# A change to a kernel

A Trainium2 kernel in raw Bass for eight cores. Each change is traced through the code before it is run; then its result is given, and at the end why.

## The inputs

From the reference program:

~~~python
kernel_name = 'mk_adj_resnorm_d1_adj_r2_9a4e15'
_drawn_inputs = setup_inputs
def setup_inputs(seed: int=0):
    np.random.seed(seed)
    _w = jnp.asarray
    def _rec_inputs():
        import jax
        import jax.numpy as jnp
        _gk = jax.random.key(seed)
        x = 7.22e-05 + 1 * jax.random.normal(jax.random.fold_in(_gk, 1), (128, 128, 512), jnp.float32)
        _a = jax.random.bernoulli(jax.random.fold_in(_gk, 2), 0.03125, (128, 128, 128))
        _a = jnp.logical_or(_a, jnp.eye(128, dtype=bool))
        adj = _a.astype(jnp.int32)
        return (x, adj)
    x, adj = _rec_inputs()
    def _L0_gnn_setup():
        import jax, jax.numpy as jnp
        import numpy as np
        import math
        D_MODEL = 512
        N_HEADS = 16
        D_HEAD = D_MODEL // N_HEADS
        B, S = (4, 1024)
        key = jax.random.key(seed)
        ks = jax.random.split(key, 10)
        x = jax.random.normal(ks[0], (B, S, D_MODEL), dtype=jnp.float32)
        mask = jax.random.randint(ks[1], (B, S, S), 0, 2, dtype=jnp.int32)
        eye = jnp.eye(S, dtype=jnp.int32)[None]
        mask = jnp.maximum(mask, eye)
        std = 1.0 / math.sqrt(D_MODEL)
        Wq = jax.random.normal(ks[2], (D_MODEL, D_MODEL), dtype=jnp.float32) * std
        Wk = jax.random.normal(ks[3], (D_MODEL, D_MODEL), dtype=jnp.float32) * std
        Wv = jax.random.normal(ks[4], (D_MODEL, D_MODEL), dtype=jnp.float32) * std
        Wo = jax.random.normal(ks[5], (D_MODEL, D_MODEL), dtype=jnp.float32) * std
        bq = jnp.zeros((D_MODEL,), dtype=jnp.float32)
        bk = jnp.zeros((D_MODEL,), dtype=jnp.float32)
        bv = jnp.zeros((D_MODEL,), dtype=jnp.float32)
        bo = jnp.zeros((D_MODEL,), dtype=jnp.float32)
        return {'x': x, 'mask': mask, 'Wq': Wq, 'bq': bq, 'Wk': Wk, 'bk': bk, 'Wv': Wv, 'bv': bv, 'Wo': Wo, 'bo': bo}
    _L0_gnn_all = _L0_gnn_setup()
    _L0_gnn_in = {k: v for k, v in _L0_gnn_all.items() if k in ('Wq', 'bq', 'Wk', 'bk', 'Wv', 'bv', 'Wo', 'bo')}
    del _L0_gnn_all
    return {'x': x, 'adj': adj, 'L0_gnn_Wq': _L0_gnn_in['Wq'], 'L0_gnn_bq': _L0_gnn_in['bq'], 'L0_gnn_Wk': _L0_gnn_in['Wk'], 'L0_gnn_bk': _L0_gnn_in['bk'], 'L0_gnn_Wv': _L0_gnn_in['Wv'], 'L0_gnn_bv': _L0_gnn_in['bv'], 'L0_gnn_Wo': _L0_gnn_in['Wo'], 'L0_gnn_bo': _L0_gnn_in['bo']}
def setup_inputs(seed=0):
    import zlib
    import numpy as np
    out = dict(_drawn_inputs(seed))
    spreads = {'L0_gnn_bq': (0.0, 0.1),
     'L0_gnn_bk': (0.0, 0.1),
     'L0_gnn_bv': (0.0, 0.1),
     'L0_gnn_bo': (0.0, 0.1)}
    factors = {}
    for name, (base, spread) in spreads.items():
        noise = np.random.default_rng([zlib.crc32(name.encode()), seed]).standard_normal(out[name].shape)
        drawn = base * np.exp(spread * noise) if base else spread * noise
        out[name] = jnp.asarray(drawn.astype(out[name].dtype))
    for name, factor in factors.items():
        out[name] = (out[name] * factor).astype(out[name].dtype)
    return out
~~~

## The kernel

This version passes the check below. Lines that stand in the diff are not repeated here, as marked.

~~~python
from contextlib import ExitStack
import concourse.bass as bass
import numpy as np
from concourse import mybir
ALU = mybir.AluOpType
ACT = mybir.ActivationFunctionType
F32 = mybir.dt.float32
F32R = mybir.dt.float32r
I32 = mybir.dt.int32
AX_X = mybir.AxisListType.X
NCORES = 8
P = 128
GB = 4
# ... lines 14 to 20 stand in the diff
    HC = H // KC
    TOK = GB * S
    NG = NB // GB
    SCALE = float(DH) ** -0.5
    assert S == P and KC == GB == HC == 4 and NB % GB == 0 and NG >= 2 and NG % 2 == 0
    NU = NG * KC
    K, Q, V, O = range(4)
    A, B = range(2)
    ROW_SLOTS = 6
    V_SLOTS = 7
# ... lines 31 to 37 stand in the diff
        def bank(name, shape):
            return ctx.enter_context(nc.psum_tensor(name, shape, F32))
        def sem(name):
            return ctx.enter_context(nc.semaphore(name))
# ... lines 42 to 47 stand in the diff
        q_all = sb("q_all", [P, 2, TOK])
        v = sb("v", [P, V_SLOTS, D])
        probs = [sb(f"probs{i}", [P, H, S]) for i in range(2)]
        probsT = sb("probsT", [P, H, S])
        oT_hi = sb("oT_hi", [P, OT_SLOTS, TOK], F32R)
        oT_lo = sb("oT_lo", [P, OT_SLOTS, TOK], F32R)
        rows = sb("rows", [P, ROW_SLOTS, D])
# ... lines 55 to 64 stand in the diff
        inv_sum = sb("inv_sum", [P, 2, H])
        moments = sb("moments", [P, GB, 6])
        mean_var = sb("mean_var", [P, GB, 2])
        var_eps = sb("var_eps", [P, GB])
        rstd = sb("rstd", [P, GB])
        minus_half = sb("minus_half", [P, 1])
        eps = sb("eps", [P, 1])
        scores = bank("scores", [P, HC, GB * S])
        pT_bank = [bank(f"pT_bank{i}", [P, HC * S]) for i in range(2)]
        kq_bank = bank("kq_bank", [P, TOK])
# ... lines 75 to 88 stand in the diff
        q_done, q_ready = sem("q_done"), sem("q_ready")
        scores_done, masked, max_ready = sem("scores_done"), sem("masked"), sem("max_ready")
        exp_ready, inv_ready, probs_ready = sem("exp_ready"), sem("inv_ready"), sem("probs_ready")
        pT_done, pT_ready = sem("pT_done"), sem("pT_ready")
        mask_ready, v_done, v_ready = sem("mask_ready"), sem("v_done"), sem("v_ready")
        o_done, o_hi_ready, o_lo_ready = sem("o_done"), sem("o_hi_ready"), sem("o_lo_ready")
        y_done, bo_added, y_added = sem("y_done"), sem("bo_added"), sem("y_added")
# ... lines 96 to 105 stand in the diff
            return rows[:, c, :] if g == 1 else x_raw[:, c % 2, :]
        def v_batch(u, slot):
            r = u % KC
            if u < 2:
                b = 2 * u + slot
            elif r == 3:
                b = u + 2 + slot
            elif (r, slot) in ((0, A), (2, B)):
                b = u + 3 - r // 2
            else:
                return None
            return b if b < NB else None
        def o_batch(u, slot):
            r = u % KC
            if u >= KC and (r == 1 or (r, slot) in ((0, B), (2, A))):
                return u - 4 + (r == 2 or (r, slot) == (1, B))
            return None
        def o_batches(u):
            return [o_batch(u, slot) for slot in (A, B) if o_batch(u, slot) is not None]
        def o_bank(b, slot=None):
            if b < FINAL:
                return pT_bank[slot][:]
            return kq_bank[:] if b == FINAL else scores[:, b - FINAL - 1, :]
        def oT_cells(u):
            return oT_hi[:, u % OT_SLOTS, :], oT_lo[:, u % OT_SLOTS, :]
        def ot_bank(half):
            return scores[:, HC - 1, :] if half == 1 else oy_bank[:]
        def ot_cols(half):
            return slice(0, TOK) if half is None else slice(half * TOK // 2, (half + 1) * TOK // 2)
        def qk_bank(u, which):
            return oy_bank if (u, which) == (0, Q) else kq_bank
        def row_slot(b):
            return b % ROW_SLOTS
        def row_uses(b):
            return b // ROW_SLOTS + 1
        def row_cells(b):
            return rows[:, row_slot(b), :]
        def heads(i):
            return slice(HC * i, HC * (i + 1))
        def upto(eng, semaphore, count):
            if count > 0:
                eng.wait_ge(semaphore, count)
        def splits_x(u):
            r, g = u % KC, (u + 5) // KC
            if not 2 <= g < NG or r not in (0, 3):
                return []
            return [(g, c) for c in ((0, 1) if r == 3 else (2, 3))]
        block = ctx.enter_context(nc.Block())
        @block.sync
# ... lines 155 to 163 stand in the diff
            def load_adj(b):
# ... lines 165 to 208 stand in the diff
            load_x(2, 1)
            for u in range(3, NU):
                if u >= KC and u + 4 < NB:
                    load_adj(u + 4)
                for b in o_batches(u - 1):
                    store(b)
                for g, c in splits_x(u):
                    if c < 2:
                        load_x(g, c + 2)
                    elif g + 1 < NG:
                        load_x(g + 1, c - 2)
                if u + 1 < NB:
                    load_rows(u + 1)
            for b in range(FINAL, NB):
                store(b)
            for slot in range(ROW_SLOTS):
# ... lines 225 to 230 stand in the diff
                                        xT_hi[g % 2][:, c, :].bitcast(F32),
                                        ALU.subtract).then_inc(xT_lo_ready, 1)
            def mask(b):
                g, i = divmod(b, GB)
                pool.wait_ge(adj_loaded[i], 16 * (g + 1))
                upto(pool, masked, KC * KC * (g - 1))
                nc.gpsimd.tensor_scalar(mask_add[:, g % 2, i, :], adj_in[:, i, :], 0.0, MASKED,
                                        ALU.is_equal, ALU.mult).then_inc(mask_ready, 1)
            def add_bo(b):
                if b == 0:
                    pool.wait_ge(bo_loaded, 16)
                pool.wait_ge(rows_loaded[row_slot(b)], 16 * row_uses(b))
                nc.gpsimd.tensor_tensor(row_cells(b), row_cells(b), bo_all[:],
                                        ALU.add).then_inc(bo_added, 1)
            def inverse_deviation(b):
                cell = slice(b % GB, b % GB + 1)
                pool.wait_ge(mean_ready, b + 1)
                nc.gpsimd.tensor_tensor(var_eps[:, cell], mean_var[:, b % GB, 1:2], eps[:],
                                        ALU.add).then_inc(var_ready, 1)
                pool.wait_ge(var_ready, b + 1)
                nc.gpsimd.tensor_tensor(rstd[:, cell], var_eps[:, cell], minus_half[:],
                                        ALU.pow).then_inc(rstd_ready, 1)
            nc.gpsimd.memset(ident[:], 0.0).then_inc(cleared, 1)
            pool.wait_ge(cleared, 1)
            nc.gpsimd.affine_select(out=ident[:], in_=ident[:], compare_op=ALU.not_equal, fill=1.0, base=0,
                                    pattern=[[-1, P]], channel_multiplier=1).then_inc(ident_ready, 1)
            nc.gpsimd.memset(minus_half[:], -0.5).then_inc(cleared, 1)
            nc.gpsimd.memset(eps[:], EPS).then_inc(cleared, 1)
# ... lines 259 to 275 stand in the diff
                    add_bo(u + 1)
            for b in range(FINAL, NB):
                inverse_deviation(b)
        @block.scalar
# ... lines 280 to 287 stand in the diff
                nc.scalar.activation(xT_hi[g % 2][:, c, :], x_staged(g, c), ACT.Copy).then_inc(xT_hi_ready, 1)
            def k_out(u):
                c = u % KC
# ... lines 291 to 297 stand in the diff
                for h in range(HC * i, HC * (i + 1)):
                    last = nc.scalar.activation(probs[two][:, h, :], probs[two][:, h, :], ACT.Exp,
                                                bias=neg_max[:, two, h:h + 1],
                                                accum_out=exp_sum[:, two, h:h + 1])
                last.then_inc(exp_ready, 1)
            def probsT_out(u, i):
                act.wait_ge(pT_done, GB * u + i + 1)
                if u == 0:
                    act.wait_ge(xT_lo_first, KC)
                upto(act, o_done, u)
                nc.scalar.activation(probsT[:, heads(i), :].rearrange("p h q -> p (h q)"), pT_bank[i % 2][:],
                                     ACT.Copy).then_inc(pT_ready, 1)
            def oT_high(u, half=None):
# ... lines 311 to 357 stand in the diff
                exps(u, 1)
# ... lines 359 to 370 stand in the diff
            exps(LAST, 3)
            for i in range(GB):
                probsT_out(LAST, i)
            oT_high(LAST, 0)
            oT_high(LAST, 1)
        @block.vector
# ... lines 377 to 389 stand in the diff
                                        xT_hi[g % 2][:, c, :].bitcast(F32),
                                        ALU.subtract).then_inc(xT_lo_first, 1)
            def q_out(u):
# ... lines 393 to 400 stand in the diff
                    dve.wait_ge(mask_ready, GB * g + i + 1)
                dve.wait_ge(scores_done, u + 1)
                if (u, i) == (0, 0):
                    dve.wait_ge(w_lo_ready[K], 2)
                    dve.wait_ge(w_lo_ready[Q], 2)
                if (u, i) == (1, 0):
                    dve.wait_ge(w_lo_ready[V], KC)
                upto(dve, pT_done, GB * (u - 2) + i + 1)
                nc.vector.tensor_tensor(probs[u % 2][:, heads(i), :],
                                        scores[:, :, i * S:(i + 1) * S],
                                        mask_add[:, g % 2, i, :].unsqueeze(1).broadcast_to([P, HC, S]),
                                        ALU.add).then_inc(masked, 1)
            def maxima(u, i):
                two = u % 2
                dve.wait_ge(masked, GB * u + i + 1)
                nc.vector.tensor_reduce(neg_max[:, two, heads(i)], probs[two][:, heads(i), :], axis=AX_X,
                                        op=ALU.max, negate=True).then_inc(max_ready, 1)
            def masked_maxima(u, i):
                masked_scores(u, i)
                masked_scores(u, i + 1)
                maxima(u, i)
                maxima(u, i + 1)
            def normalise(u, i):
                two = u % 2
                dve.wait_ge(exp_ready, GB * u + i + 1)
                nc.vector.reciprocal(inv_sum[:, two, heads(i)], exp_sum[:, two, heads(i)]).then_inc(inv_ready, 1)
                dve.wait_ge(inv_ready, GB * u + i + 1)
                nc.vector.tensor_tensor(probs[two][:, heads(i), :], probs[two][:, heads(i), :],
                                        inv_sum[:, two, heads(i)].unsqueeze(2).broadcast_to([P, HC, S]),
                                        ALU.mult).then_inc(probs_ready, 1)
            def oT_low(u, half=None):
# ... lines 432 to 444 stand in the diff
                nc.vector.tensor_tensor(row_cells(b), o_bank(b, slot), row_cells(b),
                                        ALU.add).then_inc(y_added, 1)
            def moments_of(b):
                dve.wait_ge(y_added, b + 1)
                nc.vector.bn_stats(moments[:, b % GB, :], row_cells(b)).then_inc(moments_ready, 1)
            def mean_and_variance(b):
                dve.wait_ge(moments_ready, b + 1)
                nc.vector.bn_aggr(mean_var[:, b % GB, :], moments[:, b % GB, :]).then_inc(mean_ready, 1)
            def result(b):
                cell = b % GB
                dve.wait_ge(rstd_ready, b + 1)
                nc.vector.tensor_scalar(row_cells(b), row_cells(b), mean_var[:, cell, 0:1],
                                        rstd[:, cell:cell + 1], ALU.subtract, ALU.mult).then_inc(normed, 1)
            def evict(u, slot):
                if v_batch(u, slot) is not None:
                    v_out(v_batch(u, slot), slot)
# ... lines 461 to 504 stand in the diff
                    evict(u - 1, B)
                for b in o_batches(u - 1):
                    moments_of(b)
                    mean_and_variance(b)
                for b in o_batches(u - 1):
                    result(b)
                masked_maxima(u, 0)
                masked_maxima(u, 2)
                q_out(u + 1)
                oT_low(u - 1)
# ... lines 515 to 533 stand in the diff
                residual(b)
                moments_of(b)
                mean_and_variance(b)
                if b > FINAL:
                    result(b - 1)
            result(NB - 1)
        @block.tensor
        def _(pe):
            def three_passes(dst, left, right, ready=None, chunks=range(KC)):
                for c in chunks:
                    if ready is not None:
                        ready(c)
                    for a, b in ((0, 0), (0, 1), (1, 0)):
                        last = nc.tensor.matmul(dst, left[a](c), right[b](c), start=(c == 0 and a == b),
# ... lines 548 to 568 stand in the diff
                elif u > 1:
                    pe.wait_ge(q_ready, u)
                project(u, K, k_done)
            def q_of(u):
                if u > 0:
                    pe.wait_ge(k_ready, u + 1)
                project(u, Q, q_done)
            def v_of(b, u, slot):
                g, cols = b // GB, slice(b % GB * S, (b % GB + 1) * S)
                upto(pe, pT_ready, GB * (u - 1) + 3 + slot)
                def ready(c):
                    if b == 0:
                        pe.wait_ge(w_lo_ready[V], c + 1)
                    x_ready(g, c)
                three_passes(pT_bank[slot][:],
                             [lambda c: xT_hi[g % 2][:, c, cols], lambda c: xT_lo[g % 2][:, c, cols]],
                             [lambda c: w_hi[V][:, c, :], lambda c: w_lo[V][:, c, :]],
                             ready if b % GB == 0 else None).then_inc(v_done, 1)
            def scores_of(u):
                pe.wait_ge(k_ready, u + 1)
                pe.wait_ge(q_ready, u + 1)
                upto(pe, masked, GB * u)
                for i in range(GB):
                    cols = slice(i * S, (i + 1) * S)
                    for j in range(HC):
                        head = slice(DH * j, DH * (j + 1))
                        last = nc.tensor.matmul(scores[:, j, cols], q_all[head, u % 2, cols], k_all[head, u % 2, cols],
                                                start=True, stop=True, tile_position=(DH * j, 0))
                last.then_inc(scores_done, 1)
            def probs_transposed(u, i):
                pe.wait_ge(probs_ready, GB * u + i + 1)
                if i >= 2:
                    pe.wait_ge(pT_ready, GB * u + i - 1)
                elif v_batch(u, i) is not None:
                    pe.wait_ge(v_ready, v_batch(u, i) + 1)
                elif o_batch(u, i) is not None:
                    pe.wait_ge(y_added, o_batch(u, i) + 1)
                else:
                    upto(pe, pT_ready, GB * (u - 1) + 3 + i)
                for j in range(HC):
                    last = nc.tensor.transpose(pT_bank[i % 2][:, j * S:(j + 1) * S],
                                               probs[u % 2][:, HC * i + j, :], ident[:])
                last.then_inc(pT_done, 1)
            def attention_out(u, half=None):
                g, c = divmod(u, KC)
                pe.wait_ge(v_ready, GB * (g + 1))
                if u == 0:
                    pe.wait_ge(q_ready, 1)
                else:
                    pe.wait_ge(o_lo_ready, u)
                for i in range(GB) if half is None else (2 * half, 2 * half + 1):
                    pe.wait_ge(pT_ready, GB * u + i + 1)
                    for j in range(HC):
                        h = HC * c + j
                        last = nc.tensor.matmul(ot_bank(half)[DH * j:DH * (j + 1), i * S:(i + 1) * S],
                                                v[:, (GB * g + i) % V_SLOTS, DH * h:DH * (h + 1)],
                                                probsT[:, HC * i + j, :],
                                                start=True, stop=True, tile_position=(0, DH * j))
                last.then_inc(o_done, 1)
            def output_projection(b, slot=None, chunks=range(KC)):
                g, cols = b // GB, slice(b % GB * S, (b % GB + 1) * S)
                def ready(c):
                    if b == 0:
                        pe.wait_ge(w_lo_ready[O], c + 1)
                    pe.wait_ge(o_lo_ready, KC * g + c + 1 + (b >= NB - GB // 2 and c == KC - 1))
                last = three_passes(o_bank(b, slot),
                                    [lambda c: oT_cells(KC * g + c)[0][:, cols],
                                     lambda c: oT_cells(KC * g + c)[1][:, cols]],
                                    [lambda c: w_hi[O][:, c, :], lambda c: w_lo[O][:, c, :]],
                                    ready if b % GB == 0 or b >= FINAL else None, chunks)
                if KC - 1 in chunks:
                    last.then_inc(y_done, 1)
            def fill(u, slot):
                if v_batch(u, slot) is not None:
                    v_of(v_batch(u, slot), u, slot)
                if o_batch(u, slot) is not None:
                    upto(pe, pT_ready, GB * (u - 1) + 3 + slot)
                    output_projection(o_batch(u, slot), slot)
# ... lines 647 to 654 stand in the diff
            fill(0, A)
# ... lines 656 to 661 stand in the diff
                probs_transposed(u - 1, 2)
                probs_transposed(u - 1, 3)
                q_of(u + 1)
                if u > 1:
# ... lines 666 to 678 stand in the diff
                output_projection(b, None, (0, 1))
            for b in range(FINAL, NB):
                output_projection(b, None, (2,))
            for i in range(GB):
                probs_transposed(LAST, i)
            attention_out(LAST, 0)
            attention_out(LAST, 1)
            for b in range(FINAL, NB):
                output_projection(b, None, (3,))
def kernel(x, adj, L0_gnn_Wq, L0_gnn_bq, L0_gnn_Wk, L0_gnn_bk, L0_gnn_Wv, L0_gnn_bv, L0_gnn_Wo, L0_gnn_bo):
    import concourse.bacc as bacc
    from concourse.bass_utils import run_bass_kernel_spmd
    x, adj = np.asarray(x), np.asarray(adj)
    NB, S, D = x.shape
    per_core, KC = NB // NCORES, D // P
    def column_blocks(w):
        return np.asarray(w).reshape(KC, P, KC, P).transpose(2, 1, 0, 3).reshape(KC, P, D)
    def row_chunks(w):
        return np.asarray(w).reshape(KC, P, D)
    def columns(b):
        return np.asarray(b).reshape(KC, P).T
# ... lines 700 to 707 stand in the diff
        own = slice(core * per_core, (core + 1) * per_core)
        xT = x[own].reshape(per_core // GB, GB * S, KC, P).transpose(0, 2, 3, 1)
        arrays = {"xT": xT, "x": x[own], "adj": adj[own], **shared}
        maps.append({name: np.ascontiguousarray(a) for name, a in arrays.items()})
    nc = bacc.Bacc("TRN2", target_bir_lowering=False, num_devices=1)
    args = [nc.dram_tensor(name, a.shape, mybir.dt.from_np(a.dtype), kind="ExternalInput").ap()
            for name, a in maps[0].items()]
    args.append(nc.dram_tensor("result", (per_core, S, D), F32, kind="ExternalOutput").ap())
    gnn_attention(nc, *args)
    r = run_bass_kernel_spmd(nc, maps, core_ids=list(range(NCORES)))
    return np.concatenate([r.results[c]["result"] for c in range(NCORES)], axis=0)
~~~

## The check

Each version is built for the chip and then run in the instruction-level simulator with its race detector on. The run must end, and the outputs must be finite and agree with the reference within bounds. A version can fail by a data race, a semaphore race, a deadlock, NaN or inf, wrong values, a read of memory that it has not written, or a refusal by the build. The simulator fills memory that was never written with NaN and refuses most reads of bytes that still belong to an earlier tile.

## Change 1, to the kernel above

~~~diff
--- before.py
+++ after.py
@@ -14,7 +14,7 @@
 DH = 32
 MASKED = -3.0e38
 EPS = 1e-5
-def gnn_attention(nc, xT, x, adj, Wk, Wq, Wv, Wo, bk, bq, bv, bo, out):
+def gnn_attention(nc, xT, x, adj, Wk, Wq, Wv, Wo, bkqv, bo, out):
     NB, S, D = x.shape
     KC = D // P
     H = D // DH
@@ -31,7 +31,7 @@
     OT_SLOTS = 6
     LAST = NU - 1
     FINAL = NB - GB
-    WARM_UP = 7
+    WARM_UP = 10
     with ExitStack() as ctx:
         def sb(name, shape, dt=F32):
             return ctx.enter_context(nc.sbuf_tensor(name, shape, dt))
@@ -42,6 +42,7 @@
         w_hi = [sb(f"w{w}_hi", [P, KC, D], F32R) for w in "kqvo"]
         w_lo = [sb(f"w{w}_lo", [P, KC, D], F32R) for w in "kqvo"]
         x_raw = sb("x_raw", [P, 2, TOK])
+        w_raw = sb("w_raw", [P, D])
         xT_hi = [sb(f"xT_hi{i}", [P, KC, TOK], F32R) for i in range(2)]
         xT_lo = [sb(f"xT_lo{i}", [P, KC, TOK], F32R) for i in range(2)]
         k_all = sb("k_all", [P, 2, TOK])
@@ -55,10 +56,7 @@
         adj_in = sb("adj_in", [P, GB, S], I32)
         mask_add = sb("mask_add", [P, 2, GB, S])
         ident = sb("ident", [P, P])
-        bk_col = sb("bk_col", [P, KC])
-        bq_col = sb("bq_col", [P, KC])
-        bq_scaled = sb("bq_scaled", [P, KC])
-        bv_all = sb("bv_all", [P, D])
+        bias_cols = sb("bias_cols", [P, 3 * KC])
         bo_all = sb("bo_all", [P, D])
         neg_max = sb("neg_max", [P, 2, H])
         exp_sum = sb("exp_sum", [P, 2, H])
@@ -75,14 +73,13 @@
         oy_bank = bank("oy_bank", [P, TOK])
         x_loaded = [[sem(f"x{i}_loaded{c}") for c in range(KC)] for i in range(2)]
         w_loaded = [[sem(f"w{w}_loaded{i}") for i in range(KC)] for w in "kqvo"]
-        bqk_loaded, bv_loaded, bo_loaded = sem("bqk_loaded"), sem("bv_loaded"), sem("bo_loaded")
+        biases_loaded, bo_loaded = sem("biases_loaded"), sem("bo_loaded")
         adj_loaded = [sem(f"adj_loaded{i}") for i in range(GB)]
         rows_loaded = [sem(f"rows_loaded{i}") for i in range(ROW_SLOTS)]
         rows_stored = [sem(f"rows_stored{i}") for i in range(ROW_SLOTS)]
         cleared, ident_ready = sem("cleared"), sem("ident_ready")
         w_hi_ready = [sem(f"w{w}_hi_ready") for w in "kqvo"]
         w_lo_ready = [sem(f"w{w}_lo_ready") for w in "kqvo"]
-        bq_ready = sem("bq_ready")
         xT_hi_ready = sem("xT_hi_ready")
         xT_lo_first, xT_lo_ready = sem("xT_lo_first"), sem("xT_lo_ready")
         k_done, k_ready = sem("k_done"), sem("k_ready")
@@ -96,10 +93,15 @@
         moments_ready, mean_ready = sem("moments_ready"), sem("mean_ready")
         var_ready, rstd_ready, normed = sem("var_ready"), sem("rstd_ready"), sem("normed")
         def w_staged(w, i):
-            if w == O or w < V and i >= 2:
-                return x_raw[:, i % 2 if w == O else w, :]
-            buf, cell = (probs[1], i) if w == V else (probs[0], 2 * i + w)
-            return buf[:, HC * cell:HC * (cell + 1), :].rearrange("p h k -> p (h k)")
+            if w == V:
+                return probs[1][:, HC * i:HC * (i + 1), :].rearrange("p h k -> p (h k)")
+            if w < V and i < 2:
+                return probs[0][:, HC * (2 * i + w):HC * (2 * i + w + 1), :].rearrange("p h k -> p (h k)")
+            if w < V:
+                return rows[:, GB, :] if (w, i) == (Q, 3) else v[:, GB + 2 * (i - 2) + w, :]
+            return (rows[:, GB + 1, :], x_raw[:, 0, :], x_raw[:, 1, :], w_raw[:])[i]
+        def bias(w, c):
+            return bias_cols[:, KC * w + c:KC * w + c + 1]
         def x_staged(g, c):
             if g == 0:
                 return probsT[:, HC * c:HC * (c + 1), :].rearrange("p h q -> p (h q)")
@@ -155,9 +157,9 @@
         def _(sp):
             def load_x(g, c):
                 if g == 2 and c < 2:
-                    sp.wait_ge(w_lo_ready[O], c + 3)
+                    sp.wait_ge(w_lo_ready[O], c + 2)
                 elif g >= 2:
-                    sp.wait_ge(xT_lo_ready, KC * (g - 2) + c - 1)
+                    sp.wait_ge(xT_lo_ready, KC * (g - 1) + c - 1)
                 sp.dma_start(x_staged(g, c), xT[g, c]).then_inc(x_loaded[g % 2][c], 16)
             def load_weight(w, dram, i):
                 sp.dma_start(w_staged(w, i), dram[i]).then_inc(w_loaded[w][i], 16)
@@ -165,44 +167,38 @@
                 upto(sp, mask_ready, b - GB + 1)
                 sp.dma_start(adj_in[:, b % GB, :], adj[b]).then_inc(adj_loaded[b % GB], 16)
             def load_rows(b):
+                if b < GB:
+                    sp.wait_ge(xT_lo_ready, b + 1)
+                elif b < ROW_SLOTS:
+                    sp.wait_ge(*((w_lo_ready[Q], KC) if b == GB else (w_lo_ready[O], 1)))
                 upto(sp, rows_stored[row_slot(b)], 16 * (row_uses(b) - 1))
                 sp.dma_start(row_cells(b), x[b]).then_inc(rows_loaded[row_slot(b)], 16)
             def store(b):
                 sp.wait_ge(normed, b + 1)
                 sp.dma_start(out[b], row_cells(b)).then_inc(rows_stored[row_slot(b)], 16)
             load_weight(K, Wk, 0)
-            for c in range(KC):
+            load_x(0, 0)
+            load_weight(Q, Wq, 0)
+            for c in range(1, KC):
                 load_x(0, c)
-            load_weight(Q, Wq, 0)
-            sp.dma_start(bk_col[:], bk).then_inc(bqk_loaded, 16)
-            sp.dma_start(bq_col[:], bq).then_inc(bqk_loaded, 16)
             load_weight(K, Wk, 1)
             load_weight(Q, Wq, 1)
+            sp.dma_start(bias_cols[:], bkqv).then_inc(biases_loaded, 16)
             for b in range(GB):
                 load_adj(b)
             for i in range(KC):
                 load_weight(V, Wv, i)
-            sp.dma_start(bv_all[:], bv.partition_broadcast(P)).then_inc(bv_loaded, 16)
             load_weight(K, Wk, 2)
             load_weight(Q, Wq, 2)
             for c in range(KC):
                 load_x(1, c)
-            sp.wait_ge(w_lo_ready[K], 3)
             load_weight(K, Wk, 3)
-            sp.wait_ge(w_lo_ready[Q], 3)
             load_weight(Q, Wq, 3)
+            for i in range(KC):
+                load_weight(O, Wo, i)
             for b in range(GB, 2 * GB):
                 load_adj(b)
             sp.dma_start(bo_all[:], bo.partition_broadcast(P)).then_inc(bo_loaded, 16)
-            sp.wait_ge(w_lo_ready[K], 4)
-            load_weight(O, Wo, 0)
-            sp.wait_ge(w_lo_ready[Q], 4)
-            load_weight(O, Wo, 1)
-            sp.wait_ge(w_lo_ready[O], 1)
-            load_weight(O, Wo, 2)
-            sp.wait_ge(w_lo_ready[O], 2)
-            load_weight(O, Wo, 3)
-            sp.wait_ge(xT_lo_first, 2 * KC)
             for b in range(GB):
                 load_rows(b)
             load_x(2, 0)
@@ -225,6 +221,10 @@
                 sp.wait_ge(rows_stored[slot], 16 * len(range(slot, NB, ROW_SLOTS)))
         @block.gpsimd
         def _(pool):
+            def w_low(w, i):
+                pool.wait_ge(w_hi_ready[w], i + 1)
+                nc.gpsimd.tensor_tensor(w_lo[w][:, i, :], w_staged(w, i), w_hi[w][:, i, :].bitcast(F32),
+                                        ALU.subtract).then_inc(w_lo_ready[w], 1)
             def xT_low(g, c):
                 pool.wait_ge(xT_hi_ready, KC * g + c + 1)
                 nc.gpsimd.tensor_tensor(xT_lo[g % 2][:, c, :], x_staged(g, c),
@@ -259,17 +259,26 @@
             for b in range(GB):
                 mask(b)
             pool.wait_ge(cleared, 3)
-            for u in range(1, NU):
+            for c in range(KC):
+                xT_low(1, c)
+            w_low(K, 3)
+            mask(GB)
+            mask(GB + 1)
+            for u in range(2, NU):
                 for b in o_batches(u - 1):
                     inverse_deviation(b)
+                if u == 2:
+                    w_low(O, 0)
+                    w_low(O, 1)
+                    mask(GB + 2)
+                    mask(GB + 3)
+                if u == 3:
+                    w_low(O, 2)
+                    w_low(O, 3)
+                    for b in range(GB):
+                        add_bo(b)
                 if u >= KC and u + 4 < NB:
                     mask(u + 4)
-                elif u < KC:
-                    mask(u + 3)
-                if u == 3:
-                    mask(u + 4)
-                    for b in range(GB):
-                        add_bo(b)
                 for g, c in splits_x(u):
                     xT_low(g, c)
                 if 3 <= u < NU - 1:
@@ -280,8 +289,7 @@
         def _(act):
             def w_high(w, i):
                 act.wait_ge(w_loaded[w][i], 16)
-                nc.scalar.activation(w_hi[w][:, i, :], w_staged(w, i), ACT.Copy,
-                                     scale=SCALE if w == Q else 1.0).then_inc(w_hi_ready[w], 1)
+                nc.scalar.activation(w_hi[w][:, i, :], w_staged(w, i), ACT.Copy).then_inc(w_hi_ready[w], 1)
             def xT_high(g, c):
                 act.wait_ge(x_loaded[g % 2][c], 16 * (g // 2 + 1))
                 upto(act, q_done, KC * (g - 1))
@@ -291,7 +299,7 @@
                 act.wait_ge(k_done, u + 1)
                 upto(act, scores_done, u - 1)
                 nc.scalar.activation(k_all[:, u % 2, :], kq_bank[:],
-                                     ACT.Identity, bias=bk_col[:, c:c + 1]).then_inc(k_ready, 1)
+                                     ACT.Identity, bias=bias(K, c)).then_inc(k_ready, 1)
             def exps(u, i):
                 two = u % 2
                 act.wait_ge(max_ready, GB * u + i + 1)
@@ -311,47 +319,48 @@
                 cols = ot_cols(half)
                 act.wait_ge(o_done, u + 1 + (half or 0))
                 upto(act, y_done, GB * ((u - OT_SLOTS) // KC + 1))
-                nc.scalar.activation(oT_cells(u)[0][:, cols], ot_bank(half)[:, cols],
-                                     ACT.Copy).then_inc(o_hi_ready, 1)
+                nc.scalar.activation(oT_cells(u)[0][:, cols], ot_bank(half)[:, cols], ACT.Identity,
+                                     bias=bias(V, u % KC)).then_inc(o_hi_ready, 1)
             w_high(K, 0)
-            for c in range(KC):
+            xT_high(0, 0)
+            w_high(Q, 0)
+            for c in range(1, KC):
                 xT_high(0, c)
-            w_high(Q, 0)
             w_high(K, 1)
-            act.wait_ge(bqk_loaded, 32)
+            w_high(Q, 1)
+            act.wait_ge(biases_loaded, 16)
             k_out(0)
-            w_high(Q, 1)
             w_high(V, 0)
             w_high(V, 1)
+            w_high(V, 2)
             k_out(1)
-            w_high(V, 2)
             w_high(V, 3)
             w_high(K, 2)
             w_high(Q, 2)
             exps(0, 0)
             exps(0, 1)
+            xT_high(1, 0)
             exps(0, 2)
+            xT_high(1, 1)
             exps(0, 3)
+            xT_high(1, 2)
+            xT_high(1, 3)
+            k_out(2)
+            for i in range(GB):
+                probsT_out(0, i)
             w_high(K, 3)
-            k_out(2)
-            xT_high(1, 0)
-            probsT_out(0, 0)
-            probsT_out(0, 1)
-            w_high(Q, 3)
-            probsT_out(0, 2)
-            probsT_out(0, 3)
             exps(1, 0)
             exps(1, 1)
-            xT_high(1, 1)
+            w_high(Q, 3)
             exps(1, 2)
             exps(1, 3)
-            xT_high(1, 2)
-            xT_high(1, 3)
+            k_out(3)
             oT_high(0)
             for u in range(2, LAST):
                 for g, c in splits_x(u):
                     xT_high(g, c)
-                k_out(u + 1)
+                if u > 2:
+                    k_out(u + 1)
                 for i in range(GB):
                     probsT_out(u - 1, i)
                 exps(u, 0)
@@ -359,12 +368,14 @@
                 oT_high(u - 1)
                 exps(u, 2)
                 exps(u, 3)
-                if u == 2:
-                    for i in range(KC):
-                        w_high(O, i)
-            for i in range(GB):
-                probsT_out(LAST - 1, i)
+                if u < KC:
+                    w_high(O, 2 * u - 4)
+                    w_high(O, 2 * u - 3)
+            probsT_out(LAST - 1, 0)
+            probsT_out(LAST - 1, 1)
             exps(LAST, 0)
+            probsT_out(LAST - 1, 2)
+            probsT_out(LAST - 1, 3)
             exps(LAST, 1)
             oT_high(LAST - 1)
             exps(LAST, 2)
@@ -377,13 +388,8 @@
         def _(dve):
             def w_low(w, i):
                 dve.wait_ge(w_hi_ready[w], i + 1)
-                if w == Q:
-                    nc.vector.scalar_tensor_tensor(w_lo[w][:, i, :], w_staged(w, i), SCALE,
-                                                   w_hi[w][:, i, :].bitcast(F32), ALU.mult,
-                                                   ALU.subtract).then_inc(w_lo_ready[w], 1)
-                else:
-                    nc.vector.tensor_tensor(w_lo[w][:, i, :], w_staged(w, i), w_hi[w][:, i, :].bitcast(F32),
-                                            ALU.subtract).then_inc(w_lo_ready[w], 1)
+                nc.vector.tensor_tensor(w_lo[w][:, i, :], w_staged(w, i), w_hi[w][:, i, :].bitcast(F32),
+                                        ALU.subtract).then_inc(w_lo_ready[w], 1)
             def xT_low(g, c):
                 dve.wait_ge(xT_hi_ready, KC * g + c + 1)
                 nc.vector.tensor_tensor(xT_lo[g % 2][:, c, :], x_staged(g, c),
@@ -393,8 +399,8 @@
                 c = u % KC
                 dve.wait_ge(q_done, u + 1)
                 upto(dve, scores_done, u - 1)
-                nc.vector.tensor_scalar(q_all[:, u % 2, :], qk_bank(u, Q)[:], bq_scaled[:, c:c + 1], None,
-                                        ALU.add).then_inc(q_ready, 1)
+                nc.vector.tensor_scalar(q_all[:, u % 2, :], qk_bank(u, Q)[:], bias(Q, c), SCALE,
+                                        ALU.add, ALU.mult).then_inc(q_ready, 1)
             def masked_scores(u, i):
                 g = u // KC
                 if u % KC == 0:
@@ -432,13 +438,17 @@
                 cols = ot_cols(half)
                 dve.wait_ge(o_hi_ready, u + 1 + (half or 0))
                 hi, lo = oT_cells(u)
-                nc.vector.tensor_tensor(lo[:, cols], ot_bank(half)[:, cols], hi[:, cols].bitcast(F32),
-                                        ALU.subtract).then_inc(o_lo_ready, 1)
+                nc.vector.scalar_tensor_tensor(lo[:, cols], ot_bank(half)[:, cols], bias(V, u % KC),
+                                               hi[:, cols].bitcast(F32), ALU.add,
+                                               ALU.subtract).then_inc(o_lo_ready, 1)
             def v_out(b, slot):
                 dve.wait_ge(v_done, b + 1)
                 upto(dve, o_done, KC * ((b - V_SLOTS) // GB + 1))
-                nc.vector.tensor_tensor(v[:, b % V_SLOTS, :], pT_bank[slot][:], bv_all[:],
-                                        ALU.add).then_inc(v_ready, 1)
+                if b in (GB, GB + 2):
+                    dve.wait_ge(w_lo_ready[K], 3 + (b - GB) // 2)
+                if b == GB + 1:
+                    dve.wait_ge(w_lo_ready[Q], 3)
+                nc.vector.tensor_copy(v[:, b % V_SLOTS, :], pT_bank[slot][:]).then_inc(v_ready, 1)
             def residual(b, slot=None):
                 dve.wait_ge(y_done, b + 1)
                 dve.wait_ge(bo_added, b + 1)
@@ -461,44 +471,37 @@
                 if o_batch(u, slot) is not None:
                     residual(o_batch(u, slot), slot)
             w_low(K, 0)
-            for c in range(KC):
+            xT_low(0, 0)
+            w_low(Q, 0)
+            for c in range(1, KC):
                 xT_low(0, c)
-            w_low(Q, 0)
             w_low(K, 1)
-            dve.wait_ge(bqk_loaded, 32)
-            nc.vector.tensor_scalar(bq_scaled[:], bq_col[:], SCALE, None, ALU.mult).then_inc(bq_ready, 1)
             w_low(Q, 1)
-            dve.wait_ge(bq_ready, 1)
+            dve.wait_ge(biases_loaded, 16)
             q_out(0)
             for i in range(KC):
                 w_low(V, i)
-            w_low(K, 2)
-            w_low(Q, 2)
             masked_maxima(0, 0)
             masked_maxima(0, 2)
+            w_low(K, 2)
             q_out(1)
-            dve.wait_ge(bv_loaded, 16)
+            normalise(0, 0)
             evict(0, A)
-            normalise(0, 0)
             normalise(0, 1)
+            w_low(Q, 2)
             normalise(0, 2)
+            evict(0, B)
             normalise(0, 3)
-            evict(0, B)
-            w_low(K, 3)
-            xT_low(1, 0)
-            w_low(Q, 3)
             masked_maxima(1, 0)
             masked_maxima(1, 2)
             q_out(2)
-            xT_low(1, 1)
             normalise(1, 0)
             evict(1, A)
             normalise(1, 1)
+            w_low(Q, 3)
             normalise(1, 2)
             evict(1, B)
             normalise(1, 3)
-            xT_low(1, 2)
-            xT_low(1, 3)
             oT_low(0)
             for u in range(2, LAST):
                 if u > 2:
@@ -515,19 +518,21 @@
                 normalise(u, 0)
                 normalise(u, 1)
                 evict(u, A)
-                normalise(u, 2)
-                normalise(u, 3)
-                if u == 2:
-                    for i in range(KC):
-                        w_low(O, i)
+                if u < LAST - 1:
+                    normalise(u, 2)
+                    normalise(u, 3)
             masked_maxima(LAST, 0)
+            normalise(LAST - 1, 2)
+            normalise(LAST - 1, 3)
+            masked_maxima(LAST, 2)
+            oT_low(LAST - 1)
             moments_of(FINAL - 1)
             mean_and_variance(FINAL - 1)
-            masked_maxima(LAST, 2)
-            oT_low(LAST - 1)
+            normalise(LAST, 0)
+            normalise(LAST, 1)
             result(FINAL - 1)
-            for i in range(GB):
-                normalise(LAST, i)
+            normalise(LAST, 2)
+            normalise(LAST, 3)
             oT_low(LAST, 0)
             oT_low(LAST, 1)
             for b in range(FINAL, NB):
@@ -548,21 +553,23 @@
                                                 stop=(c == KC - 1 and a == 1))
                 return last
             def x_ready(g, c):
-                if g < 2:
-                    pe.wait_ge(xT_lo_first, KC * g + c + 1)
+                if g == 0:
+                    pe.wait_ge(xT_lo_first, c + 1)
                 else:
-                    pe.wait_ge(xT_lo_ready, KC * (g - 2) + c + 1)
-            def project(u, which, done):
+                    pe.wait_ge(xT_lo_ready, KC * (g - 1) + c + 1)
+            def project(u, which, done, chunks=range(KC)):
                 g, m = divmod(u, KC)
                 def ready(c):
                     if u < KC:
                         pe.wait_ge(w_lo_ready[which], m + 1)
                     x_ready(g, c)
-                three_passes(qk_bank(u, which)[:],
-                             [lambda c: w_hi[which][:, m, P * c:P * (c + 1)],
-                              lambda c: w_lo[which][:, m, P * c:P * (c + 1)]],
-                             [lambda c: xT_hi[g % 2][:, c, :], lambda c: xT_lo[g % 2][:, c, :]],
-                             ready if m == 0 or g == 0 else None).then_inc(done, 1)
+                last = three_passes(qk_bank(u, which)[:],
+                                    [lambda c: w_hi[which][:, m, P * c:P * (c + 1)],
+                                     lambda c: w_lo[which][:, m, P * c:P * (c + 1)]],
+                                    [lambda c: xT_hi[g % 2][:, c, :], lambda c: xT_lo[g % 2][:, c, :]],
+                                    ready if m == 0 or g == 0 else None, chunks)
+                if KC - 1 in chunks:
+                    last.then_inc(done, 1)
             def k_of(u):
                 if u == 1:
                     pe.wait_ge(k_ready, 1)
@@ -647,8 +654,9 @@
             pe.wait_ge(ident_ready, 1)
             for _ in range(WARM_UP):
                 nc.tensor.matmul(scores[:, 0, :P], ident[:], ident[:], start=True, stop=True)
-            k_of(0)
-            q_of(0)
+            for c in range(KC):
+                project(0, K, k_done, (c,))
+                project(0, Q, q_done, (c,))
             k_of(1)
             scores_of(0)
             q_of(1)
@@ -656,6 +664,8 @@
             fill(0, B)
             for u in range(1, LAST):
                 k_of(u + 1)
+                if u == 2:
+                    attention_out(0)
                 probs_transposed(u - 1, 0)
                 probs_transposed(u - 1, 1)
                 scores_of(u)
@@ -666,13 +676,13 @@
                     attention_out(u - 1)
                 fill(u, A)
                 fill(u, B)
-                if u == 1:
-                    attention_out(u - 1)
             scores_of(LAST)
+            probs_transposed(LAST - 1, 0)
+            probs_transposed(LAST - 1, 1)
             pe.wait_ge(q_ready, NU)
             output_projection(FINAL, None, (0, 1))
-            for i in range(GB):
-                probs_transposed(LAST - 1, i)
+            probs_transposed(LAST - 1, 2)
+            probs_transposed(LAST - 1, 3)
             attention_out(LAST - 1)
             pe.wait_ge(masked, GB * NU)
             for b in range(FINAL + 1, NB):
@@ -700,8 +710,8 @@
     shared = {
         "Wk": column_blocks(L0_gnn_Wk), "Wq": column_blocks(L0_gnn_Wq),
         "Wv": row_chunks(L0_gnn_Wv), "Wo": row_chunks(L0_gnn_Wo),
-        "bk": columns(L0_gnn_bk), "bq": columns(L0_gnn_bq),
-        "bv": np.asarray(L0_gnn_bv), "bo": np.asarray(L0_gnn_bo),
+        "bkqv": np.concatenate([columns(b) for b in (L0_gnn_bk, L0_gnn_bq, L0_gnn_bv)], axis=1),
+        "bo": np.asarray(L0_gnn_bo),
     }
     maps = []
     for core in range(NCORES):
~~~

### Trace

1. Hunks in diff order.
 - Signature: `bkqv` replaces three bias inputs; `WARM_UP` becomes 10.
 - SBUF: `w_raw` and `bias_cols` added; `bk_col`, `bq_col`, `bq_scaled`, `bv_all` removed.
 - Semaphores: `biases_loaded` replaces `bqk_loaded` and `bv_loaded`; `bq_ready` goes.
 - `w_staged`: K/Q chunks 2, 3 move to `v` slots 4 to 6 and `rows` slot 4; O moves to `rows` slot 5, `x_raw` 0, `x_raw` 1, `w_raw`.
 - Sync: new waits in `load_x` and `load_rows`, new load order, O loads issued early.
 - Pool: gains `w_low(K, 3)`, all `w_low(O, i)` and all `xT_low(1, c)`; masks and `add_bo` move.
 - Scalar: Q scaling leaves `w_high`; `oT_high` adds bias V; O chunks split over u=2 and u=3; tail reordered.
 - Vector: `q_out` scales, `oT_low` adds the bias, `v_out` copies with three waits, order changes.
 - Tensor: `project` takes chunks, K/Q of unit 0 interleave, `attention_out(0)` moves to u=2, tail reordered.
 - Host: biases concatenated.

2. Operands and space. `bias_cols` is [P, 12], and the host gives three [P, 4] blocks in order K, Q, V, matching `bias(w, c)`. `w_raw` adds 2 KiB per partition while `bv_all` gives back 2 KiB, so growth is negligible. `scalar_tensor_tensor` in `oT_low` has one PSUM tensor, one SBUF tensor and a pointer scalar, within the Trainium skill's PSUM limit of one PSUM tensor input. The pool's new subtractions use SBUF only.

3. Bias arithmetic. Does dropping the bias from `v` change the result? Softmax rows sum to one, so adding bv to the attention output is equal. The bank holds O transposed, with partition DH*j+d of unit c being feature 128c+partition, so column `bias(V, u % KC)` fits. Q becomes (xWq + bq)*SCALE, equal to the former value. These close.

4. Unit 0 projections. K goes to `kq_bank` and Q to `oy_bank`, in separate banks. Each starts at c=0 and signals at c=3. Interleaving does not clear the other's written bits.

5. K/Q staging in `v`. K2 is in slot 4, Q2 in slot 5, K3 in slot 6. `v_out(4)` waits K>=3, `v_out(5)` waits Q>=3, `v_out(6)` waits K>=4. Slots 0 to 3 carry no weights. All three overwrites are guarded.

6. `w_lo_ready[K]` now has two incrementing engines. Can pool's K3 increment meet the K>=3 wait in place of vector's K2? Scalar issues `w_high(K, 3)` after `k_out(2)`, which waits `k_done` 3. The tensor engine's unit 2 K projection first waits `w_lo_ready[K]` 3. Pool waits `w_hi_ready[K]` 4, so its increment follows that K>=3. The counts are ordered.

7. `rows` and x(1). `load_rows(b)` for b=0..3 waits `xT_lo_ready` b+1, and pool's `xT_low(1, b)` supplies it. Row 4 waits Q=4; row 5 waits O=1, its staged O chunk 0. `load_x(2, 2)` waits 4*1+2-1=5, the count of `xT_low(2, 0)`, the last reader of `x_raw` 0. `load_x(3, 0)` waits 7, the count of (2, 2). The shifted counts agree.

8. `attention_out(0)` at u=2 follows `k_of(3)`. It needs `v_ready` 4 (batches 0 to 3, evicted in u=0 and u=1), `q_ready` 1 and `pT_ready` 4. Scalar runs `k_out(3)` before `oT_high(0)`, matching the tensor order. `probsT_out(1, i)` waits `o_done` 1, which protects `probsT`.

9. O staging through `x_raw`. Chunk 1 sits in `x_raw[:, 0, :]` and chunk 2 in `x_raw[:, 1, :]`. `load_x(2, 0)` overwrites slot 0 after `w_lo_ready[O]` 2; `load_x(2, 1)` overwrites slot 1 after `w_lo_ready[O]` 3. The data is protected, but can those counts be reached when the loads are needed?

10. Scalar, trip u=2. `splits_x(2)` has r=2, so it is empty. At the end `if u < KC` gives `w_high(O, 0)` and `w_high(O, 1)`; `w_hi_ready[O]` becomes 2. Pool's u=2 `w_low(O, 0)` and `w_low(O, 1)` bring `w_lo_ready[O]` to 2, releasing `load_x(2, 0)`.

11. Scalar, trip u=3. `splits_x(3)` has r=3 and g=(3+5)//4=2; with 16 batches per core NG=4, so it returns (2, 0) and (2, 1). The loop starts with `xT_high(g, c)`. `xT_high(2, 0)` passes. `xT_high(2, 1)` waits `x_loaded[0][1]` for 16*(2//2+1)=32. Only `load_x(0, 1)` has incremented that semaphore, leaving it at 16; the other 16 come from `load_x(2, 1)`.

12. Sync stands at `sp.wait_ge(w_lo_ready[O], c + 2)` with c=1, a wait for 3. The only incrementer of O is pool. Its third, `w_low(O, 2)` in trip u=3, waits `w_hi_ready[O]` 3. That increment comes only from scalar's `w_high(O, 2*u - 4)` with u=3, placed after `exps(3, 3)` in the same trip. Scalar cannot get there, because it is held at the top of trip 3 by step 11.

13. The cycle: scalar `xT_high(2, 1)` → sync `load_x(2, 1)` → pool `w_low(O, 2)` → scalar `w_high(O, 2)`, behind the first in scalar's program order. Could another path raise a count? Vector's former `w_low(O, i)` calls are removed, and the early `load_weight(O, Wo, i)` loads only make data available; they do not touch `w_hi_ready[O]`. The previous code converted all four O chunks at u=2, and this split moves chunk 2 behind the blocked read. No timing avoids it.

14. Does anything stop the run earlier? Vector's u=1 `w_low(Q, 3)` waits for scalar after `exps(1, 1)`, whose maxima precede it on vector. Pool's `w_low(K, 3)` waits for scalar's u=1 prologue, whose needs are already issued. Tensor's `k_of(3)` gets K=4 from pool. Trip 2 is reached. The tail reorderings lie past the block.

15. Weighing: the reused staging cells seem guarded and the shared K semaphore is ordered. The cycle in step 13 is certain on every schedule, at scalar trip u=3. The forecast is a hang with scalar, sync and pool waiting on each other.

Verdict before the run: it deadlocks (chance of passing: 3 in 100).

### Result

The version deadlocked.

~~~text
DeadlockException: Deadlock detected!
simulate(): machine quiescent with 15 timeline(s) still parked — deadlock:
  Core 0: ACT waits for SP, SP waits for PL, PL waits for ACT.
  Core 0: ACT is stuck at I-522 (EventSemaphore, just before kernel.py:296): x0_loaded1 (Sem101) is 16 and must be >= 32. SP I-101 (DMACopy, kernel.py:163) would add 16, but SP is stuck at it.
  Core 0: SP is stuck at I-101 (DMACopy, kernel.py:163): wo_lo_ready (Sem151) is 2 and must be >= 3. PL I-233 (TensorTensor, kernel.py:226) would add 1, but PL is stuck at it; 1 more instruction would add to it.
  Core 0: PL is stuck at I-233 (TensorTensor, kernel.py:226): wo_hi_ready (Sem147) is 2 and must be >= 3. ACT I-562 (Activation, kernel.py:292) would add 1, but comes 29 instructions after I-522, where ACT is stuck; 1 more instruction would add to it.
  Core 0: DVE is stuck at I-1237 (EventSemaphore, just before kern
~~~

## Trying a fix

Steps 11 to 13 found this: `x0_loaded1` 16 of 32 holds ACT, `wo_lo_ready` 2 of 3 holds SP, `wo_hi_ready` 2 of 3 holds PL. Staging chunks 0 and 1 in `x_raw` removes the trip 3 dependency while keeping the split; `rows` then takes chunk 2.

~~~diff
--- before.py
+++ after.py
@@ -100,5 +100,5 @@
             if w < V:
                 return rows[:, GB, :] if (w, i) == (Q, 3) else v[:, GB + 2 * (i - 2) + w, :]
-            return (rows[:, GB + 1, :], x_raw[:, 0, :], x_raw[:, 1, :], w_raw[:])[i]
+            return (x_raw[:, 0, :], x_raw[:, 1, :], rows[:, GB + 1, :], w_raw[:])[i]
         def bias(w, c):
             return bias_cols[:, KC * w + c:KC * w + c + 1]
@@ -158,5 +158,5 @@
             def load_x(g, c):
                 if g == 2 and c < 2:
-                    sp.wait_ge(w_lo_ready[O], c + 2)
+                    sp.wait_ge(w_lo_ready[O], c + 1)
                 elif g >= 2:
                     sp.wait_ge(xT_lo_ready, KC * (g - 1) + c - 1)
@@ -171,5 +171,5 @@
                     sp.wait_ge(xT_lo_ready, b + 1)
                 elif b < ROW_SLOTS:
-                    sp.wait_ge(*((w_lo_ready[Q], KC) if b == GB else (w_lo_ready[O], 1)))
+                    sp.wait_ge(*((w_lo_ready[Q], KC) if b == GB else (w_lo_ready[O], 3)))
                 upto(sp, rows_stored[row_slot(b)], 16 * (row_uses(b) - 1))
                 sp.dma_start(row_cells(b), x[b]).then_inc(rows_loaded[row_slot(b)], 16)
~~~

`load_x(2, 0)` and `load_x(2, 1)` now need counts 1 and 2, both supplied after scalar trip 2. `load_rows(5)` needs count 3 only in sync's trip 4, after scalar trip 3 can finish. Each wait still covers the last reader of its cell, and no space is added. The remaining risk is a second fault in the reordered tail, though its printed bank and semaphore order appears consistent. Chance of passing: 88 in 100.

The patched version passed the check.

The pass confirms that the cycle is gone, and the check found no second fault in the reordered tail. The patched version was not run on a chip. The patch cures the fault and keeps the split of the O chunks over two trips. It gives up only the early release of row 5, whose load now waits for count 3. Converting chunk 2 in scalar's trip u=2 would also break the cycle. The three lines ran only together.

## Why change 1 failed

The rule that decides the case comes from the code: an engine's program order combined with counted waits. A counted wait cannot end while the increment that it needs lies, through other engines, behind the waiting engine's own blocked instruction.

Before the change, ACT and DVE handled all four O chunks at u=2, ahead of the read in trip 3.

A chip would be harmed: the Trainium skill's page on debugging hangs names unsatisfiable semaphore waits as a cause of hangs.

The trace in hindsight. The forecast was right, and by the real cause: steps 11 to 13 hold, and the message prints their counts.

The message confirms the part of step 14 that says trip 2 is reached. The pass of the patched version also bears out, in the simulator, the K and Q staging of step 5, the shared K semaphore of step 6, the bias arithmetic of step 3 and the tail orders that step 14 left open. The O cells of steps 7 and 9 were rearranged by the patch, so their first placement is not settled by that pass. No deciding step rested on left-out lines.

To carry over. When a conversion is split over loop trips, and its staging cell is then reused by a load that waits for that conversion, check that the converting engine reaches the split-off part before its own first wait for that load.
